# A change to a kernel

A Trainium2 kernel in Tile for eight cores. Each change is traced through the code before it is run; then its result is given, and at the end why.

## The inputs

From the reference program:

~~~python
kernel_name = 'mk_adj_resnorm_d4_adj_r2_817e0f'
~~~

The reference program's inputs, by name, type and shape, before any split over the cores:

~~~text
x: bfloat16 [2048, 256]
adj: bfloat16 [2048, 2048]
L0_gnn_W: bfloat16 [4, 64, 64]
L0_gnn_V: bfloat16 [4, 2, 64, 1]
L0_gnn_enc_bn_gamma: bfloat16 [256]
L0_gnn_enc_bn_beta: bfloat16 [256]
L0_gnn_enc_mlp_W: bfloat16 [256, 256]
L0_gnn_enc_mlp_b: bfloat16 [256]
L0_gnn_enc_mlp_bn_gamma: bfloat16 [256]
L0_gnn_enc_mlp_bn_beta: bfloat16 [256]
L0_gnn_dec_mlp_W: bfloat16 [256, 256]
L0_gnn_dec_mlp_b: bfloat16 [256]
L0_gnn_dec_mlp_bn_gamma: bfloat16 [256]
L0_gnn_dec_mlp_bn_beta: bfloat16 [256]
L1_gnn_W: bfloat16 [256, 256]
L2_gnn_Wq: bfloat16 [256, 256]
L2_gnn_bq: bfloat16 [256]
L2_gnn_Wk: bfloat16 [256, 256]
L2_gnn_bk: bfloat16 [256]
L2_gnn_Wv: bfloat16 [256, 256]
L2_gnn_bv: bfloat16 [256]
L3_gnn_W: bfloat16 [256, 256]
L3_gnn_b: bfloat16 [256]
~~~

## The kernel

This version passes the check below.

~~~python
import concourse.bass as bass
from concourse import mybir
from concourse.kernels.custom_comms.operand import get_peer_info
from concourse.libnrt import ArmIdentity
from concourse.masks import make_identity
CORES = ("core_a", "core_b", "hbm")
AF = mybir.ActivationFunctionType
OP = mybir.AluOpType
AX = mybir.AxisListType
BF = mybir.dt.bfloat16
F32 = mybir.dt.float32
I32 = mybir.dt.int32
ET = mybir.EngineType
EPS_BN = 1e-6
EPS_LN = 1e-5
EPS_DEG = 1e-8
def input_shard_spec():
    return {"x": (CORES, None), "adj": (CORES, None)}
def kernel(tc, ins, outs):
    nc = tc.nc
    groups = [list(range(8))]
    out = outs[0]
    with tc.sbuf_pool(name="sb", bufs=1) as sb:
        def tile(shape, dt, name, tag=None, bufs=1):
            return sb.tile(shape, dt, name=name, tag=tag or name, bufs=bufs)
        recv = {}
        half, quarter = ([128, 8, 256], BF), ([128, 8, 128], BF)
        for name, (shape, dt) in dict(
            f2=([128, 8, 256], BF), xw=([128, 8, 2, 4, 66], BF), st1=([128, 8, 12], F32),
            st2=([128, 8, 12], F32), h00=quarter, h01=quarter, h10=quarter, h11=quarter, st3=([128, 8, 12], F32),
            x100=quarter, x101=quarter, x110=quarter, x111=quarter,
            x2t0=half, x2t1=half, v=([128, 8, 2, 256], BF), x30=half, x31=half, o0=half, o1=half,
        ).items():
            recv[name] = tile(shape, dt, "g_" + name)
        names = list(recv)
        with tc.collective(replica_groups=groups, shared_outs=[t[120:128] if n == "f2" else t[:] for n, t in recv.items()], sems=len(names)) as cc:
            def gather(name, src, pattern="R p f -> S p R f", dst=None):
                sem = cc.sems[names.index(name)]
                dst = recv[name][:] if dst is None else dst
                inc = cc.remote_dma_broadcast_einops(dst, src, remote_sem=sem, repeat=pattern)
                cc.wait_inc(sem, inc, acquire=[dst])
                return recv[name]
            def collect(srcs, dst):
                by_place = {(a.logical, a.pa.rid): a.pa for a in (ArmIdentity(k, n=128) for k in range(128))}
                for arm in tc.SwitchCoreId([ET.Pool, ET.SP], n=128):
                    rank = arm.logical % 8
                    chip = [by_place[arm.logical - rank + r, arm.pa.rid] for r in range(8)]
                    routes = [get_peer_info(pa, chip[0]) for pa in chip]
                    if rank:
                        for name, src in srcs:
                            cc.remote_dma(recv[name][:, rank, :], src, remote_sem=cc.sems[names.index(name)], pid=routes[rank].peer_pid,
                                          routing_id=routes[rank].peer_routing_id, dma_engine_mask=routes[rank].peer_dma_mask)
                    else:
                        for c, (name, src) in enumerate(srcs):
                            nc.sync.dma_start(out=dst[:, c, 0], in_=src)
                            got = recv[name][:, 1:8, :]
                            cc.wait_inc(cc.sems[names.index(name)], sum(bin(p.peer_dma_mask).count("1") for p in routes[1:]), acquire=[got])
                            nc.sync.dma_start(out=dst[:, c, 1:8], in_=got)
            with tc.manual_schedule(engines={ET.PE, ET.DVE, ET.Activation}):
                body(tc, nc, sb, tile, ins, out, gather, recv, collect)
def body(tc, nc, sb, tile, ins, out, gather, recv, collect):
    V, S, PE, G = nc.vector, nc.scalar, nc.tensor, nc.gpsimd
    def ts(out, in0, s1, op0, s2=None, op1=None):
        if op1 is None:
            V.tensor_scalar(out=out, in0=in0, scalar1=s1, scalar2=None, op0=op0)
        else:
            V.tensor_scalar(out=out, in0=in0, scalar1=s1, scalar2=s2, op0=op0, op1=op1)
    def tt(out, a, b, op, eng=None):
        (eng or V).tensor_tensor(out=out, in0=a, in1=b, op=op)
    def stt(out, a, s, b, op0, op1):
        V.scalar_tensor_tensor(out=out, in0=a, scalar=s, in1=b, op0=op0, op1=op1)
    wl = tile([128, 2, 64], BF, "wl")
    nc.scalar.dma_start(out=wl[:], in_=ins["L0_gnn_W"][:, :, :].rearrange("(c h) d e -> (h d) c e", h=2))
    vb = tile([128, 2, 2, 64], BF, "vb")
    for hh, eng in enumerate((nc.sync, nc.scalar)):
        eng.dma_start(out=vb[hh * 64:(hh + 1) * 64].rearrange("p c k e -> p c (k e)"),
                      in_=ins["L0_gnn_V"][:, :, :, :].rearrange("(c t) k d o -> t c (k d o)", t=2)[hh:hh + 1].to_broadcast([64, 2, 128]))
    x = tile([128, 2, 256], BF, "x")
    nc.sync.dma_start(out=x[:], in_=ins["x"][:, :].rearrange("(c p) f -> p c f", p=128))
    adj = tile([128, 2, 2048], BF, "adj")
    for q in range(2):
        nc.sync.dma_start(out=adj[:, :, q * 1024:(q + 1) * 1024], in_=ins["adj"][:, q * 1024:(q + 1) * 1024].rearrange("(c p) j -> p c j", p=128))
    wnames = ["L0_gnn_enc_mlp_W", "L0_gnn_dec_mlp_W", "L1_gnn_W", "L2_gnn_Wq", "L2_gnn_Wk", "L2_gnn_Wv", "L3_gnn_W"]
    vec_names = ["L0_gnn_enc_bn_gamma", "L0_gnn_enc_bn_beta", "L0_gnn_enc_mlp_b", "L0_gnn_enc_mlp_bn_gamma",
                 "L0_gnn_enc_mlp_bn_beta", "L0_gnn_dec_mlp_b", "L0_gnn_dec_mlp_bn_gamma", "L0_gnn_dec_mlp_bn_beta",
                 "L2_gnn_bq"]
    nv = len(vec_names)
    wall = tile([128, len(wnames), 2, 256], BF, "wall")
    wload = {n: wall[:, k] for k, n in enumerate(wnames)}
    vecs = tile([16, 256], BF, "vecs")
    rows = tile([1, 2, 256], BF, "rows")
    ones = tile([128, 128], BF, "ones")
    V.memset(ones[:], 1.0)
    wv = tile([128, 2, 3, 128], BF, "wv")
    V.memset(wv[:], 0.0)
    warm = tile([128, 2], F32, "warm")
    S.activation(warm[:], ones[:, 0:2], AF.Sigmoid)
    ident = tile([128, 128], BF, "ident")
    make_identity(nc, ident[:])
    f2g = recv["f2"]
    G.memset(f2g[0:96], 0.0)
    G.memset(f2g[96:120], 0.0)
    bd = tile([128, 2, 128], BF, "bd")
    V.memset(bd[:], 0.0)
    xwo = tile([128, 2, 4, 66], BF, "xwo")
    V.memset(xwo[:, :, :, 64:66], 1.0)
    identf = tile([128, 8], F32, "identf")
    V.tensor_copy(identf[:], ident[:, 120:128])
    onecol = tile([128, 1], F32, "onecol")
    V.tensor_reduce(out=onecol[:], in_=identf[:, 4:8], axis=AX.X, op=OP.add)
    ident2 = tile([128, 128], BF, "ident2")
    ts(ident2[:], ident[:], 2.0, OP.mult)
    nmean = tile([128, 128], BF, "nmean")
    V.memset(nmean[:], -1.0 / 256.0)
    with tc.psum_pool(name="psA", bufs=1) as ps:
        def ptile(shape, dt, tag, bufs):
            return ps.tile(shape, dt, name=tag, tag=tag, bufs=bufs)
        def small(shape, dt):
            return ptile(shape, dt, "small", 2)
        def preheat(n):
            hz = small([128, 512], F32)
            for k in range(n):
                PE.matmul(hz[:], lhsT=ones[:], rhs=ones[:].unsqueeze(1).to_broadcast([128, 4, 128]), start=True, stop=True)
        preheat(6)
        px = small([128, 2, 2, 128], BF)
        for fc in range(2):
            for c in range(2):
                PE.transpose(px[:, fc, c, :], x[:, c, fc * 128:(fc + 1) * 128], ident[:])
        xt = tile([128, 2, 256], BF, "xt")
        S.copy(xt[:], px[:].rearrange("p a b c -> p a (b c)"))
        preheat(2)
        wvm = tile([128, 2, 2, 64], F32, "wvm")
        wvr = tile([128, 2, 2], F32, "wvr")
        tt(wvm[:], vb[:], wl[:].unsqueeze(2).to_broadcast([128, 2, 2, 64]), OP.mult)
        V.tensor_reduce(out=wvr[:], in_=wvm[:], axis=AX.X, op=OP.add)
        wvf = wv[:].rearrange("p a k b -> p (a k b)")
        for hh in range(2):
            rws = slice(hh * 64, (hh + 1) * 64)
            o = 120 + hh
            V.tensor_copy(wvf[rws, o:o + 387:386], wvr[rws, :, 1])
        for hh in range(2):
            rws = slice(hh * 64, (hh + 1) * 64)
            o = (1 + hh) * 128 + 124 + hh
            V.tensor_copy(wvf[rws, o:o + 387:386], wvr[rws, :, 0])
        p = small([128, 256], F32)
        for c in range(2):
            PE.matmul(p[:], lhsT=wv[:, c, 0, :], rhs=xt[:, c, :], start=(c == 0), stop=(c == 1))
        f2 = tile([128, 256], BF, "f2")
        ts(f2[:], p[:], onecol[:, 0:1], OP.add)
        gather("f2", f2[120:128], dst=f2g[120:128])
        f1 = tile([128, 4, 256], BF, "f1", "f1")
        for c in range(2):
            p = small([128, 2, 256], F32)
            for hh in range(2):
                PE.matmul(p[:, hh, :], lhsT=wv[:, c, 1 + hh, :], rhs=xt[:, c, :], start=True, stop=True)
            if c == 0:
                tt(f1[:, 0:2, :], p[:], identf[:, 0:2].unsqueeze(2).to_broadcast([128, 2, 256]), OP.add)
            else:
                for hh in range(2):
                    S.activation(f1[:, 2 + hh, :], p[:, hh, :], AF.Identity, bias=identf[:, 2 + hh:3 + hh])
        for hh in range(2):
            rws = slice(hh * 64, (hh + 1) * 64)
            V.tensor_copy(bd[rws, :, hh * 64:(hh + 1) * 64], wl[rws, :, :])
        p = small([128, 2, 2, 128], F32)
        for c in range(2):
            for fc in range(2):
                PE.matmul(p[:, c, fc, :], lhsT=xt[:, fc, c * 128:(c + 1) * 128], rhs=bd[:, fc, :], start=True, stop=True)
        S.copy(xwo[:, :, :, 0:64], p[:].rearrange("p c f (h d) -> p c (f h) d", d=64))
        xwg = gather("xw", xwo[:], pattern="R p c h d -> S p R c h d")
        V.memset(wall[:, :, 0, 0:1], 0.0)
        for n in wnames[:2]:
            nc.sync.dma_start(out=wload[n], in_=ins[n][:, :].rearrange("(c p) f -> p c f", p=128))
        for k, n in enumerate(vec_names):
            nc.sync.dma_start(out=vecs[k:k + 1, :], in_=ins[n][:].unsqueeze(0))
        for n in wnames[2:]:
            nc.sync.dma_start(out=wload[n], in_=ins[n][:, :].rearrange("(c p) f -> p c f", p=128))
        for k, n in enumerate(("L2_gnn_bv", "L3_gnn_b")):
            nc.sync.dma_start(out=rows[:, k, :], in_=ins[n][:].unsqueeze(0))
        adjt = tile([128, 16, 256], BF, "adjt")
        def adj_transpose(q, c, copy):
            p = small([128, 4, 128], BF)
            for k in range(4):
                jc = 4 * q + k
                PE.transpose(p[:, k, :], adj[:, c, jc * 128:(jc + 1) * 128], ident[:])
            copy(adjt[:, 4 * q:4 * q + 4, c * 128:(c + 1) * 128], p[:])
        et = [tile([128, 16, 256], BF, "et%d" % h) for h in range(4)]
        nm01 = tile([128, 16, 256], BF, "nm01")
        dg = [tile([128, 2, 128], BF, "dg%d" % h) for h in range(4)]
        nmax = tile([128, 4, 2], BF, "nmax")
        wrow = tile([128, 4, 2], BF, "wrow")
        mxs, zs = {}, {}
        def z_group(g):
            h, q = divmod(g, 4)
            z = ptile([128, 4, 256], F32, "z", 2)
            for k in range(4):
                jc = 4 * q + k
                PE.matmul(z[:, k, :], lhsT=f2g[:, jc // 2, (jc % 2) * 128:(jc % 2 + 1) * 128], rhs=f1[:, h, :], start=True, stop=True)
            S.activation(et[h][:, 4 * q:4 * q + 4, :], z[:], AF.Sigmoid)
        def prod(h, q, eng=None):
            sl = slice(4 * q, 4 * q + 4)
            tt(et[h][:, sl, :], et[h][:, sl, :], adjt[:, sl, :], OP.mult, eng)
        def tree(h, n, eng=None):
            if n == 8:
                mx = mxs[h] = tile([128, 8, 256], BF, "mx%d" % h, "mx", 2)
                tt(mx[:], et[h][:, 0:8, :], et[h][:, 8:16, :], OP.max, eng)
            else:
                mx = mxs[h]
                tt(mx[:, 0:n, :], mx[:, 0:n, :], mx[:, n:2 * n, :], OP.max, eng)
        pmx = {}
        def max_transpose(h):
            p = pmx[h] = small([128, 2, 128], BF)
            for c in range(2):
                PE.transpose(p[:, c, :], mxs[h][:, 0, c * 128:(c + 1) * 128], ident[:])
        def max_diag(h):
            nm = tile([128, 2], F32, "nm%d" % h)
            V.tensor_reduce(out=nm[:], in_=pmx[h][:], axis=AX.X, op=OP.max, negate=True)
            for c in range(2):
                ts(dg[h][:, c, :], ident[:], nm[:, c:c + 1], OP.mult, 0.0, OP.min)
            ts(nmax[:, h, :], nm[:], 0.0, OP.min)
        mbs = {}
        def max_bcast_mm(h):
            mbs[h] = small([128, 256], F32)
            PE.matmul(mbs[h][:], lhsT=ones[:], rhs=dg[h][:].rearrange("p c i -> p (c i)"), start=True, stop=True)
        def max_bcast_copy(h):
            mb = tile([128, 256], BF, "mb%d" % h)
            V.tensor_copy(mb[:], mbs[h][:])
            mbs[h] = mb
        def sub(h, q):
            sl = slice(4 * q, 4 * q + 4)
            tt(et[h][:, sl, :], et[h][:, sl, :], mbs[h][:].unsqueeze(1).to_broadcast([128, 4, 256]), OP.add)
        def exp_sb(h, q):
            S.activation(et[h][:, 8 * q:8 * q + 8, :], et[h][:, 8 * q:8 * q + 8, :], AF.Exp)
        def exp_ps(h, q):
            db = dg[h][:].rearrange("p c i -> p (c i)").unsqueeze(1).to_broadcast([128, 2, 256])
            z = ptile([128, 4, 256], F32, "z", 2)
            for k in range(2):
                jc = 4 * q + 2 * k
                PE.matmul(z[:, 2 * k:2 * k + 2, :], lhsT=ident[:], rhs=et[h][:, jc:jc + 2, :], start=True, stop=False)
                PE.matmul(z[:, 2 * k:2 * k + 2, :], lhsT=ones[:], rhs=db, start=False, stop=True)
            S.activation(et[h][:, 4 * q:4 * q + 4, :], z[:], AF.Exp)
        acc, nmx = [], []
        def nonedge(c, qs):
            if 0 in qs:
                nmx.append(ptile([128, 4, 66], F32, "acc", 2))
            for jc in qs:
                PE.matmul(nmx[c][:], lhsT=nm01[:, jc, c * 128:(c + 1) * 128],
                          rhs=xwg[:, jc // 2, jc % 2, :, :].rearrange("p h d -> p (h d)"), start=(jc == 0), stop=(jc == 15))
        def att(h, qs=range(4)):
            for q in qs:
                for c in range(2):
                    if len(acc) <= c:
                        acc.append(ptile([128, 4, 66], F32, "acc", 2))
                    for jc in range(4 * q, 4 * q + 4):
                        PE.matmul(acc[c][:, h, 0:65], lhsT=et[h][:, jc, c * 128:(c + 1) * 128],
                                  rhs=xwg[:, jc // 2, jc % 2, h, 0:65], start=(jc == 0), stop=(jc == 15))
        nmxs = tile([128, 2, 4, 66], F32, "nmxs")
        araw = tile([128, 2, 4, 66], F32, "araw")
        def correct(h):
            for c in range(2):
                stt(araw[:, c, h, 0:65], nmxs[:, c, h, 0:65], wrow[:, h, c:c + 1], acc[c][:, h, 0:65], OP.mult, OP.subtract)
        r = tile([128, 2, 4], F32, "r")
        flag = tile([128, 2], F32, "flag")
        xa = tile([128, 2, 4, 64], BF, "xa")
        def finish(h0, h1):
            ts(r[:, :, h0:h1], araw[:, :, h0:h1, 64], -0.5, OP.min)
            V.reciprocal(r[:, :, h0:h1], r[:, :, h0:h1])
            for c in range(2):
                tt(xa[:, c, h0:h1], araw[:, c, h0:h1, 0:64], r[:, c, h0:h1].unsqueeze(2).to_broadcast([128, h1 - h0, 64]), OP.mult)
        def edge_only(h, q, eng=None):
            sl = slice(4 * q, 4 * q + 4)
            tt(et[h][:, sl, :], et[h][:, sl, :], nm01[:, sl, :], OP.mult, eng)
        z_group(0)
        z_group(1)
        for q in range(4):
            for c in range(2):
                adj_transpose(q, c, V.tensor_copy)
            z_group(2 + q)
        prod(0, 0, G)
        for q in range(1, 4):
            prod(0, q)
        for q in range(2):
            prod(1, q, G)
        for g in range(6, 12):
            z_group(g)
        tree(0, 8)
        tree(0, 4)
        prod(1, 2)
        tree(0, 2)
        prod(1, 3)
        tree(0, 1)
        ts(nm01[:], adjt[:], 0.0, OP.is_equal)
        max_transpose(0)
        max_diag(0)
        z_group(12)
        z_group(13)
        max_bcast_mm(0)
        tree(1, 8)
        max_bcast_copy(0)
        nonedge(0, range(0, 4))
        z_group(14)
        nonedge(0, range(4, 8))
        sub(0, 0)
        tree(1, 4)
        sub(0, 1)
        tree(1, 2)
        tree(1, 1)
        z_group(15)
        for q in range(4):
            prod(2, q, G)
        for q in range(3):
            prod(3, q, G)
        nonedge(0, range(8, 16))
        nonedge(1, range(0, 8))
        max_transpose(1)
        max_diag(1)
        sub(0, 2)
        sub(0, 3)
        for q in range(2):
            exp_sb(0, q)
        exp_ps(1, 0)
        exp_ps(1, 1)
        nonedge(1, range(8, 16))
        V.tensor_copy(nmxs[:, 0], nmx[0][:])
        tree(2, 8)
        tree(2, 4)
        tree(2, 2)
        tree(2, 1)
        max_transpose(2)
        max_diag(2)
        exp_ps(1, 2)
        max_bcast_mm(2)
        ts(nm01[:], nm01[:], 0.0, OP.is_equal)
        max_bcast_copy(2)
        sub(2, 0)
        sub(2, 1)
        V.tensor_copy(nmxs[:, 1], nmx[1][:])
        exp_ps(1, 3)
        att(0)
        for q in range(4):
            edge_only(0, q, G)
        sub(2, 2)
        sub(2, 3)
        prod(3, 3)
        S.activation(wrow[:, 0:2, :], nmax[:, 0:2, :], AF.Exp)
        for q in range(2):
            exp_sb(2, q)
        tree(3, 8)
        tree(3, 4)
        tree(3, 2)
        tree(3, 1)
        att(1)
        pd = small([128, 2], F32)
        for c in range(2):
            for jc in range(16):
                PE.matmul(pd[:, c:c + 1], lhsT=adjt[:, jc, c * 128:(c + 1) * 128], rhs=ones[:, 0:1], start=(jc == 0), stop=(jc == 15))
        preheat(4)
        max_transpose(3)
        max_diag(3)
        max_bcast_mm(3)
        max_bcast_copy(3)
        sub(3, 2)
        sub(3, 3)
        dd = tile([128, 4], F32, "dd")
        ts(dd[:, 0:2], pd[:], 1.0, OP.add)
        ts(dd[:, 2:4], pd[:], EPS_DEG, OP.add)
        exp_ps(3, 0)
        exp_ps(3, 1)
        S.activation(wrow[:, 2:4, :], nmax[:, 2:4, :], AF.Exp)
        correct(0)
        correct(1)
        finish(0, 2)
        exp_sb(3, 1)
        att(2)
        preheat(2)
        for q in range(4):
            edge_only(2, q, G)
        correct(2)
        att(3)
        correct(3)
        finish(2, 4)
    with tc.psum_pool(name="psB", bufs=1, reuse_waits="tile") as ps:
        def small(shape, dt):
            return ps.tile(shape, dt, name="small", tag="small", bufs=4)
        def big(shape, dt):
            return ps.tile(shape, dt, name="big", tag="big", bufs=2)
        def wtile(shape, dt):
            return ps.tile(shape, dt, name="wt", tag="wt", bufs=1)
        hp = ps.tile([128, 512], F32, name="heat", tag="heat", bufs=1)
        def heat(n, gate=None):
            if gate is not None:
                PE.matmul(hp[0:1, 0:8], lhsT=gate.bitcast(BF)[:, 1:2], rhs=adj[:, 0, 0:8], start=True, stop=True)
            for k in range(n):
                PE.matmul(hp[:], lhsT=ident[:], rhs=adj[:, k % 2, 0:512], start=True, stop=True)
        def transposed(n):
            wt = tile([128, 2, 256], BF, "t_" + n)
            p = big([128, 2, 2, 128], BF)
            for a in range(2):
                for b in range(2):
                    PE.transpose(p[:, b, a, :], wload[n][:, a, b * 128:(b + 1) * 128], ident[:])
            S.copy(wt[:], p[:].rearrange("p a b c -> p a (b c)"))
            return wt
        def to_cols(src):
            res = []
            for fc in range(2):
                p = small([128, 2, 128], BF)
                for c in range(2):
                    PE.transpose(p[:, c, :], src[:, c, fc * 128:(fc + 1) * 128], ident[:])
                res.append(p[:].rearrange("p a b -> p (a b)"))
            return res
        def rsqrt_steps(out, var, eps, fold, name):
            n = out.shape[1]
            t = tile([128, 5, n], F32, name + "_rs")
            v, y, f, u, q = (t[:, k, :] for k in range(5))
            res = [lambda: ts(v, var, eps, OP.add) if isinstance(eps, float) else tt(v, var, eps, OP.add),
                   lambda: ts(y.bitcast(I32), v.bitcast(I32), -0.5, OP.mult, float(0x5F1FFFF9), OP.add)]
            if n > 2:
                res += [lambda: tt(u, y, y, OP.mult), lambda: tt(u, u, v, OP.mult)]
            else:
                res += [lambda k=k: stt(u[:, k:k + 1], y[:, k:k + 1], v[:, k:k + 1], y[:, k:k + 1], OP.mult, OP.mult) for k in range(n)]
            return res + [
                lambda: ts(f, y, 0.66314881, OP.mult) if fold is None else stt(f, y, 0.66314881, fold, OP.mult, OP.mult),
                lambda: stt(q, u, -2.6553948, u, OP.add, OP.mult),
                lambda: stt(out, q, 3.1702573, f, OP.add, OP.mult),
            ]
        def rsqrt(out, var, eps, fold, name):
            for step in rsqrt_steps(out, var, eps, fold, name):
                step()
        p = wtile([128, 2, 16], BF)
        for c in range(2):
            PE.transpose(p[:, c, 0:nv], vecs[0:nv, c * 128:(c + 1) * 128], ident[0:nv, 0:nv])
        vt = tile([128, 2, 16], F32, "vt")
        S.copy(vt[:, :, 0:nv], p[:, :, 0:nv])
        def vec(n):
            return vt[:, :, vec_names.index(n)]
        def bn_send(tag, srcs):
            st = tile([128, 2, 6], F32, "st_" + tag)
            for c in range(2):
                V.bn_stats(st[:, c, :], srcs[c])
            return gather(tag, st[:].rearrange("p a b -> p (a b)"))
        def bn_coef(tag, g, gamma, beta):
            mv = tile([128, 2, 2], F32, "mv_" + tag)
            sc = tile([128, 2], F32, "s_" + tag)
            nmean = tile([128, 2], F32, "nmean_" + tag)
            gv = g[:].rearrange("p r (c k) -> p c r k", c=2)
            for c in range(2):
                V.bn_aggr(mv[:, c, :], gv[:, c])
            if tag == "st3":
                heat(5, mv[:, 1, 1:2])
            steps = rsqrt_steps(sc[:], mv[:, :, 1], EPS_BN, vec(gamma), "bn_" + tag)
            for step in steps[:2]:
                step()
            ts(nmean[:], mv[:, :, 0], -1.0, OP.mult)
            for step in steps[2:]:
                step()
            t = tile([128, 2], F32, "t_" + tag)
            for c in range(2):
                stt(t[:, c:c + 1], nmean[:, c:c + 1], sc[:, c:c + 1], vec(beta)[:, c:c + 1], OP.mult, OP.add)
            return [sc[:, c:c + 1] for c in range(2)], [t[:, c:c + 1] for c in range(2)]
        def affine(dst, src, s, t):
            ts(dst[:, 0, :], src[0], s[0], OP.mult, t[0], OP.add)
            S.activation(dst[:, 1, :], src[1], AF.Identity, bias=t[1], scale=s[1])
        def linear_t(w, src, add=None):
            res = []
            for ec in range(2):
                p = small([128, 256], F32)
                if add is not None:
                    PE.matmul(p[:], lhsT=ident[:], rhs=add[:, ec, :], start=True, stop=False)
                for k in range(2):
                    PE.matmul(p[:], lhsT=w[:, k, ec * 128:(ec + 1) * 128], rhs=src[:, k, :], start=(add is None and k == 0), stop=(k == 1))
                res.append(p)
            return res
        def elu(dst, u, full, b, name):
            m = tile([128, 2, 256], F32, name + "_m", "elu_m", 1)
            e = tile([128, 2, 256], F32, name + "_e", "elu_e", 1)
            d = tile([128, 2, 256], F32, name + "_d", "elu_d", 1)
            if b is None:
                ts(m[:, 0], u[0][:], 0.0, OP.min)
                S.activation(m[:, 1], u[1][:], AF.Relu, scale=-1.0)
                bm = [-1.0, -1.0]
            else:
                ts(m[:, 0], u[0][:], b[0][:, 0:1], OP.add, 0.0, OP.min)
                S.activation(m[:, 1], u[1][:], AF.Relu, bias=b[2][:, 1:2], scale=-1.0)
                bm = [b[1][:, c:c + 1] for c in range(2)]
            heat(4)
            S.activation(e[:, 0], m[:, 0], AF.Exp)
            S.activation(e[:, 1], m[:, 1], AF.Exp, scale=-1.0)
            stt(d[:, 0], full[0][:], bm[0], m[:, 0], OP.add, OP.subtract)
            stt(d[:, 1], full[1][:], bm[1], m[:, 1], OP.add, OP.add)
            for c in range(2):
                tt(dst[:, c], d[:, c], e[:, c], OP.add)
        def bias_cols(n):
            t = tile([128, 2, 2], F32, "b_" + n)
            ts(t[:, 0, :], vec(n), -1.0, OP.add)
            ts(t[:, 1, :], vec(n), -1.0, OP.mult)
            return vec(n), t[:, 0, :], t[:, 1, :]
        xct = to_cols(xa[:].rearrange("p c h d -> p c (h d)"))
        g1 = bn_send("st1", xct)
        wenct = transposed("L0_gnn_enc_mlp_W")
        heat(1)
        p = wtile([128, 2, 128], BF)
        for c in range(2):
            PE.transpose(p[:, c, :], bd[:, c, :], ident[:])
        bdt = tile([128, 2, 128], BF, "bdt")
        S.copy(bdt[:], p[:])
        wdect = transposed("L0_gnn_dec_mlp_W")
        heat(1)
        wqt = transposed("L2_gnn_Wq")
        heat(1)
        wkt = transposed("L2_gnn_Wk")
        heat(6)
        edge_only(1, 0)
        s1, t1 = bn_coef("st1", g1, "L0_gnn_enc_bn_gamma", "L0_gnn_enc_bn_beta")
        xnt = tile([128, 2, 256], BF, "xnt")
        affine(xnt, xct, s1, t1)
        benc = bias_cols("L0_gnn_enc_mlp_b")
        bdec = bias_cols("L0_gnn_dec_mlp_b")
        u = linear_t(wenct, xnt)
        full = linear_t(wenct, xnt, xnt)
        ht = tile([128, 2, 256], BF, "ht")
        elu(ht, u, full, benc, "elu1")
        hr = tile([128, 2, 256], BF, "hr")
        hg = []
        for c in range(2):
            p = small([128, 2, 128], BF)
            for fc in range(2):
                PE.transpose(p[:, fc, :], ht[:, fc, c * 128:(c + 1) * 128], ident[:])
            (V.tensor_copy if c else S.copy)(hr[:, c, :], p[:].rearrange("p a b -> p (a b)"))
            hg.append([gather("h%d%d" % (c, f), hr[:, c, f * 128:(f + 1) * 128]) for f in range(2)])
            if c == 0:
                g2 = bn_send("st2", [ht[:, c, :] for c in range(2)])
        for q in range(1, 4):
            edge_only(1, q)
        for q in range(4):
            edge_only(3, q)
        w3t = transposed("L3_gnn_W")
        heat(6)
        s2, t2 = bn_coef("st2", g2, "L0_gnn_enc_mlp_bn_gamma", "L0_gnn_enc_mlp_bn_beta")
        w1 = wload["L1_gnn_W"]
        p = small([128, 2, 256], F32)
        for k in range(2):
            PE.matmul(p[:, k, :], lhsT=ident[:], rhs=w1[:, k, :], start=True, stop=False)
            for j in range(2):
                PE.matmul(p[:, k, :], lhsT=nmean[:], rhs=w1[:, j, :], start=False, stop=(j == 1))
        w1h = tile([128, 2, 256], BF, "w1h")
        w1l = tile([128, 2, 256], BF, "w1l")
        w1f = tile([128, 2, 256], F32, "w1f", "elu_m", 1)
        S.copy(w1h[:], p[:])
        S.copy(w1f[:], p[:])
        wm = tile([128, 3], F32, "wm")
        wvc = tile([128, 2, 256], BF, "wvc")
        bvc = tile([1, 256], BF, "bvc")
        wvl = wload["L2_gnn_Wv"]
        for k in range(2):
            S.activation(wvc[:, k, :], wvl[:, k, :], AF.Copy, scale=-1.0 / 256.0, accum_out=wm[:, k:k + 1])
        S.activation(bvc[:], rows[:, 0, :], AF.Copy, scale=-1.0 / 256.0, accum_out=wm[0:1, 2:3])
        for k in range(2):
            S.activation(wvc[:, k, :], wvl[:, k, :], AF.Identity, bias=wm[:, k:k + 1])
        S.activation(bvc[:], rows[:, 0, :], AF.Identity, bias=wm[0:1, 2:3])
        ts(flag[:], araw[:, :, 0, 64], -0.5, OP.is_lt)
        rp = tile([128, 2, 4], F32, "rp")
        stt(rp[:], r[:], -1.0, flag[:].unsqueeze(2).to_broadcast([128, 2, 4]), OP.mult, OP.mult)
        dfl = tile([128, 2, 128], BF, "dfl")
        for c in range(2):
            ts(dfl[:, c, :], ident[:], flag[:, c:c + 1], OP.mult)
        pf = wtile([128, 256], F32)
        PE.matmul(pf[:], lhsT=ones[:], rhs=dfl[:].rearrange("p c i -> p (c i)"), start=True, stop=True)
        ddi = tile([128, 4], F32, "ddi")
        steps = rsqrt_steps(ddi[:], dd[:], 0.0, None, "deg")
        for step in steps:
            step()
        t2f = tile([128, 2, 256], F32, "t2f", "f1")
        for c in range(2):
            ts(t2f[:, c, :], pf[:], t2[c], OP.mult)
        tt(w1l[:], w1f[:], w1h[:], OP.subtract)
        dsq = tile([128, 4], F32, "dsq")
        tt(dsq[:], dd[:], ddi[:], OP.mult)
        edd = tile([128, 4], F32, "edd")
        ts(edd[:], dd[:], EPS_LN, OP.mult)
        yr = tile([128, 2, 4, 64], BF, "yr")
        ac = [big([128, 4, 64], F32) for c in range(2)]
        for cj in range(2):
            for f in range(2):
                for c in range(2):
                    for h in (2 * f, 2 * f + 1):
                        for rk in range(8):
                            PE.matmul(ac[c][:, h, :], lhsT=et[h][:, 2 * rk + cj, c * 128:(c + 1) * 128],
                                      rhs=hg[cj][f][:, rk, (h % 2) * 64:(h % 2 + 1) * 64],
                                      start=(cj == 0 and rk == 0 and h == 0), stop=(cj == 1 and rk == 7), skip_group_check=True)
        for c in range(2):
            tt(yr[:, c], ac[c][:], rp[:, c, :].unsqueeze(2).to_broadcast([128, 4, 64]), OP.mult)
        p = to_cols(yr[:].rearrange("p c h d -> p c (h d)"))
        yt = tile([128, 2, 256], BF, "yt")
        u = []
        for c in range(2):
            stt(yt[:, c, :], p[c], s2[c], t2f[:, c, :], OP.mult, OP.add)
            u.append(small([128, 256], F32))
            PE.matmul(u[c][:], lhsT=bdt[:, c, :], rhs=yt[:, c, :], start=True, stop=True)
        yct = tile([128, 2, 256], BF, "yct")
        elu(yct, u, u, None, "elu2")
        u = linear_t(wdect, yct)
        full = linear_t(wdect, yct, yct)
        gt = tile([128, 2, 256], F32, "gt")
        elu(gt, u, full, bdec, "elu3")
        g3 = bn_send("st3", [gt[:, c, :] for c in range(2)])
        pw = [small([128, 256], F32) for c in range(2)]
        for c in range(2):
            for k in range(4):
                PE.matmul(pw[c][:], lhsT=xt[:, k // 2, c * 128:(c + 1) * 128], rhs=(w1h, w1l)[k % 2][:, k // 2, :],
                          start=(k == 0), stop=False)
        heat(2)
        s3, t3 = bn_coef("st3", g3, "L0_gnn_dec_mlp_bn_gamma", "L0_gnn_dec_mlp_bn_beta")
        zt = tile([128, 2, 256], BF, "zt")
        affine(zt, [gt[:, c, :] for c in range(2)], s3, t3)
        pre = []
        for c in range(2):
            p = big([128, 256], F32)
            PE.matmul(p[:], lhsT=ident[:], rhs=x[:, c, :], start=True, stop=False, skip_group_check=True)
            pre.append(p)
        for fc in range(2):
            for c in range(2):
                PE.matmul(pre[c][:, fc * 128:(fc + 1) * 128], lhsT=zt[:, fc, c * 128:(c + 1) * 128], rhs=ident[:],
                          start=False, stop=(fc == 1), skip_group_check=True)
        for c in range(2):
            for k in range(4):
                PE.matmul(pw[c][:], lhsT=zt[:, k // 2, c * 128:(c + 1) * 128], rhs=(w1h, w1l)[k % 2][:, k // 2, :],
                          start=False, stop=(k == 3))
        def ln_stats(pre, eps, fold, name, prep=None):
            mv = tile([128, 2, 2], F32, name + "_mv")
            st = tile([128, 2, 6], F32, name + "_st")
            y = tile([128, 2], F32, name + "_y")
            for c in range(2):
                if prep is not None:
                    prep(c)
                V.bn_stats(st[:, c, :], pre[c])
                if c:
                    V.bn_aggr(mv[:, 0, :], st[:, 0, :])
            V.bn_aggr(mv[:, 1, :], st[:, 1, :])
            if name == "ln1":
                heat(3)
            rsqrt(y[:], mv[:, :, 1], eps, fold, name)
            return [mv[:, c, 0:1] for c in range(2)], y
        def normalize(dst, pre, m, y):
            ts(dst, pre, m, OP.subtract, y, OP.mult)
        m, y = ln_stats([p[:] for p in pre], EPS_LN, ddi[:, 0:2], "ln1")
        x1s = tile([128, 2, 256], BF, "x1s")
        x1g = []
        for c in range(2):
            if c:
                S.activation(x1s[:, c, :], pw[c][:], AF.Identity, scale=y[:, c:c + 1])
            else:
                ts(x1s[:, c, :], pw[c][:], y[:, c:c + 1], OP.mult)
            x1g.append([gather("x1%d%d" % (c, f), x1s[:, c, f * 128:(f + 1) * 128]) for f in range(2)])
        x1q = tile([128, 2, 256], F32, "x1q")
        yq = tile([128, 2], F32, "ln1_yq")
        tt(yq[:], y[:], dd[:, 0:2], OP.mult)
        for c in range(2):
            normalize(x1q[:, c, :], pre[c][:], m[c], yq[:, c:c + 1])
        p = wtile([128, 2, 256], F32)
        for dc in range(2):
            for ec in range(2):
                PE.matmul(p[:, dc, :], lhsT=wqt[:, ec, dc * 128:(dc + 1) * 128], rhs=wkt[:, ec, :], start=(ec == 0), stop=(ec == 1))
        mqk = tile([128, 2, 256], BF, "mqk")
        S.mul(mqk[:], p[:], 1.0 / 16.0)
        bqb = tile([128, 2], BF, "bqb")
        S.copy(bqb[:], vec("L2_gnn_bq"))
        p = wtile([128, 2], F32)
        for kc in range(2):
            for ec in range(2):
                PE.matmul(p[:, kc:kc + 1], lhsT=wkt[:, ec, kc * 128:(kc + 1) * 128], rhs=bqb[:, ec:ec + 1], start=(ec == 0), stop=(ec == 1))
        gb = tile([128, 2], F32, "gb")
        S.mul(gb[:], p[:], 1.0 / 16.0)
        p = wtile([128, 256], F32)
        PE.matmul(p[:], lhsT=ones[0:1, :], rhs=rows[:, 1, :], start=True, stop=True)
        b3b = tile([128, 256], F32, "b3b")
        S.copy(b3b[:], p[:])
        heat(5)
    with tc.psum_pool(name="psC", bufs=1, reuse_waits="tile") as ps:
        def stile(shape, dt):
            return ps.tile(shape, dt, name="s", tag="s", bufs=5)
        def ttile(shape, dt):
            return ps.tile(shape, dt, name="t", tag="t", bufs=2)
        heats = []
        def heat(n, gate=None):
            if not heats:
                heats.append(ps.tile([128, 512], F32, name="heat", tag="o", bufs=1))
            if gate is not None:
                PE.matmul(heats[0][0:1, 0:8], lhsT=gate.bitcast(BF)[:, 1:2], rhs=adj[:, 0, 0:8], start=True, stop=True)
            for k in range(n):
                PE.matmul(heats[0][:], lhsT=ident[:], rhs=adj[:, k % 2, 0:512], start=True, stop=True)
        sps, nms = {}, {}
        def bias(c, q, get):
            cj, r4 = divmod(q, 2)
            p = sps[c, q] = get([128, 512], F32)
            av = adj[:, c, :].rearrange("p (r j i) -> p r j i", j=2, i=128)[:, 4 * r4:4 * r4 + 4, cj, :]
            PE.matmul(p[:], lhsT=ident2[:], rhs=av, start=True, stop=False)
        def adj_block(p, g, c, cj, start=False):
            for rk in range(8):
                PE.matmul(p[c][:], lhsT=adjt[:, 2 * rk + cj, c * 128:(c + 1) * 128], rhs=g[cj][:, rk, :],
                          start=(start and rk == 0), stop=(cj == 1 and rk == 7))
        p = [ttile([128, 256], F32) for c in range(2)]
        for c in range(2):
            PE.matmul(p[c][:], lhsT=ident[:], rhs=x1s[:, c, :], start=True, stop=False, skip_group_check=True)
        for cj, f, c in ((0, 0, 0), (0, 0, 1), (0, 1, 0), (0, 1, 1), (1, 0, 0), (1, 1, 0), (1, 0, 1), (1, 1, 1)):
            if True:
                if True:
                    for rk in range(8):
                        PE.matmul(p[c][:, f * 128:(f + 1) * 128], lhsT=adjt[:, 2 * rk + cj, c * 128:(c + 1) * 128], rhs=x1g[cj][f][:, rk, :],
                                  start=False, stop=(cj == 1 and rk == 7), skip_group_check=True)
        heat(1)
        for q in range(4):
            bias(0, q, stile)
        bias(1, 0, stile)
        heat(2)
        pre2 = tile([128, 2, 256], F32, "pre2")
        m, y = ln_stats([pre2[:, c, :] for c in range(2)], edd[:, 0:2], None, "ln2",
                        lambda c: stt(pre2[:, c, :], p[c][:], 0.0, x1q[:, c, :], OP.max, OP.add))
        x2b = tile([128, 2, 256], BF, "x2b")
        x2t = tile([128, 2, 2, 128], BF, "x2t")
        x2tg = []
        for c in range(2):
            normalize(x2b[:, c, :], pre2[:, c, :], m[c], y[:, c:c + 1])
            p = ttile([128, 2, 128], BF)
            for fc in range(2):
                PE.transpose(p[:, fc, :], x2b[:, c, fc * 128:(fc + 1) * 128], ident[:])
            (V.tensor_copy if c else S.copy)(x2t[:, c], p[:])
            x2tg.append(gather("x2t%d" % c, x2t[:, c].rearrange("p a b -> p (a b)")))
        heat(2)
        x2 = tile([128, 2, 256], F32, "x2", "gt")
        p = ttile([128, 2, 256], F32)
        for kc in range(2):
            for c in range(2):
                for k in range(2):
                    PE.matmul(p[:, kc, c * 128:(c + 1) * 128], lhsT=mqk[:, k, kc * 128:(kc + 1) * 128], rhs=x2t[:, c, k, :], start=(k == 0), stop=(k == 1))
        gtt = tile([128, 2, 256], BF, "gtt")
        for c in range(2):
            ts(gtt[:, c, :], p[:, c, :], gb[:, c:c + 1], OP.add)
        p = ttile([128, 2, 256], F32)
        for c in range(2):
            for fc in range(2):
                PE.matmul(p[:, c, :], lhsT=x2t[:, c, fc, :], rhs=wvc[:, fc, :], start=(fc == 0), stop=False)
            PE.matmul(p[:, c, :], lhsT=ones[0:1, :], rhs=bvc[:], start=False, stop=True)
        vo = tile([128, 2, 256], BF, "vo")
        S.copy(vo[:], p[:])
        nb2 = tile([128, 2], F32, "nb2")
        for c in range(2):
            stt(nb2[:, c:c + 1], m[c], -1.0, y[:, c:c + 1], OP.mult, OP.mult)
            S.activation(x2[:, c, :], pre2[:, c, :], AF.Identity, bias=nb2[:, c:c + 1], scale=y[:, c:c + 1])
        vg = gather("v", vo[:], pattern="R p c f -> S p R c f")
        pt = tile([128, 16, 2, 128], BF, "pt")
        rs = tile([128, 2], F32, "rs")
        pre = tile([128, 2, 256], F32, "pre3", "x1q")
        prs = [tile([128, 2048], BF, "pr%d" % c, "mx", 2) for c in range(2)]
        rqs = [tile([128, 4], F32, "rq%d" % c) for c in range(2)]
        mqs = [tile([128, 4], F32, "mq%d" % c) for c in range(2)]
        def score(c, q):
            cj, r4 = divmod(q, 2)
            p = sps[c, q]
            for kc in range(2):
                kv = x2tg[cj][:].rearrange("p r (k i) -> p r k i", k=2)[:, 4 * r4:4 * r4 + 4, kc, :]
                PE.matmul(p[:], lhsT=gtt[:, kc, c * 128:(c + 1) * 128], rhs=kv, start=False, stop=(kc == 1))
            V.tensor_reduce(out=mqs[c][:, q:q + 1], in_=p[:], axis=AX.X, op=OP.max)
        def row_max(c):
            nms[c] = tile([128, 1], F32, "l2nm%d" % c)
            V.tensor_reduce(out=nms[c][:], in_=mqs[c][:], axis=AX.X, op=OP.max, negate=True)
        def soft(c, q):
            S.activation(prs[c][:, q * 512:(q + 1) * 512], sps[c, q][:], AF.Exp, bias=nms[c][:, 0:1], accum_out=rqs[c][:, q:q + 1])
        fps = {}
        def flip(c, q, get):
            p = fps[c, q] = get([128, 4, 128], BF)
            for k in range(4):
                PE.transpose(p[:, k, :], prs[c][:, (4 * q + k) * 128:(4 * q + k + 1) * 128], ident[:])
        def unload(c, q):
            V.tensor_copy(pt[:, 4 * q:4 * q + 4, c, :], fps[c, q][:])
        ops = ps.tile([128, 2, 256], F32, name="o", tag="o", bufs=1)
        op = [ops[:, c, :] for c in range(2)]
        def attend(c, q):
            for k in range(4 * q, 4 * q + 4):
                cj, rk = divmod(k, 8)
                PE.matmul(op[c], lhsT=pt[:, k, c, :], rhs=vg[:, rk, cj, :], start=(k == 0), stop=(k == 15))
        def divide(c):
            V.tensor_reduce(out=rs[:, c:c + 1], in_=rqs[c][:], axis=AX.X, op=OP.add)
            V.reciprocal(rs[:, c:c + 1], rs[:, c:c + 1])
        def residual(c):
            stt(pre[:, c, :], op[c], rs[:, c:c + 1], x2[:, c, :], OP.mult, OP.add)
        mv3 = tile([128, 2, 2], F32, "ln3_mv")
        st3 = tile([128, 2, 6], F32, "ln3_st")
        y3 = tile([128, 2], F32, "ln3_y")
        xc = tile([128, 2, 256], BF, "xc")
        xct = tile([128, 2, 2, 128], BF, "xct3")
        x3s = tile([128, 2, 256], BF, "x3s")
        x3g, xws = [], []
        steps3 = [rsqrt_steps(y3[:, c:c + 1], mv3[:, c, 1:2], EPS_LN, ddi[:, 2 + c:3 + c], "ln3%d" % c) for c in range(2)]
        def ln3_stats(c):
            V.bn_stats(st3[:, c, :], pre[:, c, :])
            V.bn_aggr(mv3[:, c, :], st3[:, c, :])
        def ln3_scaled(c):
            S.copy(xc[:, c, :], pre[:, c, :])
        def ln3_flip(c, get):
            p = get([128, 2, 128], BF)
            for fc in range(2):
                PE.transpose(p[:, fc, :], xc[:, c, fc * 128:(fc + 1) * 128], ident[:])
            S.copy(xct[:, c], p[:])
        def ln3_linear(c, get):
            p = get([128, 256], F32)
            for fc in range(2):
                PE.matmul(p[:], lhsT=xct[:, c, fc, :], rhs=w3t[:, fc, :], start=(fc == 0), stop=(fc == 1))
            xws.append(p)
        x3q = tile([128, 2, 256], F32, "x3q", "pre2")
        x3h = tile([128, 2, 256], BF, "x3h")
        x3l = tile([128, 2, 256], BF, "x3l")
        yq = tile([128, 2], F32, "ln3_yq")
        def x3_residual(c):
            tt(yq[:, c:c + 1], y3[:, c:c + 1], dd[:, 2 + c:3 + c], OP.mult)
            normalize(x3q[:, c, :], pre[:, c, :], mv3[:, c, 0:1], yq[:, c:c + 1])
            stt(x3q[:, c, :], b3b[:], dsq[:, 2 + c:3 + c], x3q[:, c, :], OP.mult, OP.add)
            S.copy(x3h[:, c, :], x3q[:, c, :])
            tt(x3l[:, c, :], x3q[:, c, :], x3h[:, c, :], OP.subtract, V if c else G)
        def ln3_send(c):
            S.activation(x3s[:, c, :], xws[c][:], AF.Identity, scale=y3[:, c:c + 1])
            x3g.append(gather("x3%d" % c, x3s[:, c, :]))
        score(0, 0)
        score(0, 1)
        bias(1, 1, ttile)
        bias(1, 2, ttile)
        score(0, 2)
        score(0, 3)
        row_max(0)
        for q in range(3):
            score(1, q)
        for q in range(4):
            soft(0, q)
        bias(1, 3, stile)
        score(1, 3)
        flip(0, 0, stile)
        unload(0, 0)
        row_max(1)
        for q in range(4):
            soft(1, q)
        flip(0, 1, stile)
        attend(0, 0)
        unload(0, 1)
        flip(0, 2, stile)
        attend(0, 1)
        unload(0, 2)
        divide(0)
        flip(0, 3, stile)
        unload(0, 3)
        attend(0, 2)
        flip(1, 0, ttile)
        unload(1, 0)
        attend(0, 3)
        residual(0)
        ln3_scaled(0)
        flip(1, 1, ttile)
        unload(1, 1)
        flip(1, 2, stile)
        flip(1, 3, stile)
        unload(1, 2)
        attend(1, 0)
        unload(1, 3)
        divide(1)
        attend(1, 1)
        ln3_flip(0, stile)
        ln3_stats(0)
        for step in steps3[0]:
            step()
        attend(1, 2)
        ln3_linear(0, stile)
        attend(1, 3)
        ln3_send(0)
        x3_residual(0)
        residual(1)
        ln3_scaled(1)
        ln3_stats(1)
        ln3_flip(1, stile)
        for step in steps3[1]:
            step()
        ln3_linear(1, stile)
        ln3_send(1)
        x3_residual(1)
    with tc.psum_pool(name="psD", bufs=1, reuse_waits="tile") as ps:
        p = [ps.tile([128, 256], F32, name="big", tag="big", bufs=2) for c in range(2)]
        for c in range(2):
            adj_block(p, x3g, c, 0, start=True)
        for c in range(2):
            for a in (x3h, x3l):
                PE.matmul(p[c][:], lhsT=ident[:], rhs=a[:, c, :], start=False, stop=False)
            adj_block(p, x3g, c, 1)
        x4 = tile([128, 2, 256], BF, "x4")
        mv = tile([128, 2, 2], F32, "ln4_mv")
        st = tile([128, 2, 6], F32, "ln4_st")
        y = tile([128, 2], F32, "ln4_y")
        nb = tile([128, 1], F32, "ln4_nb")
        s0, s1 = (rsqrt_steps(y[:, c:c + 1], mv[:, c, 1:2], edd[:, 2 + c:3 + c], None, "ln4%d" % c) for c in range(2))
        V.bn_stats(st[:, 0, :], p[0][:])
        V.bn_aggr(mv[:, 0, :], st[:, 0, :])
        for step in s0[:3]:
            step()
        V.bn_stats(st[:, 1, :], p[1][:])
        s0[3]()
        s0[4]()
        V.bn_aggr(mv[:, 1, :], st[:, 1, :])
        s0[5]()
        s1[0]()
        ts(nb[:], mv[:, 0, 0:1], -1.0, OP.mult, y[:, 0:1], OP.mult)
        S.activation(x4[:, 0, :], p[0][:], AF.Identity, bias=nb[:, 0:1], scale=y[:, 0:1])
        for step in s1[1:]:
            step()
        normalize(x4[:, 1, :], p[1][:], mv[:, 1, 0:1], y[:, 1:2])
        ov = out[:, :].rearrange("(r c p) f -> p c r f", p=128, c=2)
        collect([("o%d" % c, x4[:, c, :]) for c in range(2)], ov)
~~~

## The check

Each version is built for the chip and then run in the instruction-level simulator with its race detector on. The run must end, and the outputs must be finite and agree with the reference within bounds. A version can fail by a data race, a semaphore race, a deadlock, NaN or inf, wrong values, a read of memory that it has not written, or a refusal by the build. The simulator fills memory that was never written with NaN and refuses most reads of bytes that still belong to an earlier tile. Tile gives a tile its slot at its first write; tiles of one tag take their slots in the order in which the code first writes them, while other ready work may be reordered; a deadlock over slots is found when the kernel is built.

## Change 1, to the kernel above

~~~diff
--- before.py
+++ after.py
@@ -528,10 +528,19 @@
             hg.append([gather("h%d%d" % (c, f), hr[:, c, f * 128:(f + 1) * 128]) for f in range(2)])
             if c == 0:
                 g2 = bn_send("st2", [ht[:, c, :] for c in range(2)])
-        for q in range(1, 4):
-            edge_only(1, q)
-        for q in range(4):
-            edge_only(3, q)
+        ts(flag[:], araw[:, :, 0, 64], -0.5, OP.is_lt)
+        rp = tile([128, 2, 4], F32, "rp")
+        stt(rp[:], r[:], -1.0, flag[:].unsqueeze(2).to_broadcast([128, 2, 4]), OP.mult, OP.mult)
+        dfl = tile([128, 2, 128], BF, "dfl")
+        for c in range(2):
+            ts(dfl[:, c, :], ident[:], flag[:, c:c + 1], OP.mult)
+        pf = wtile([128, 256], F32)
+        PE.matmul(pf[:], lhsT=ones[:], rhs=dfl[:].rearrange("p c i -> p (c i)"), start=True, stop=True)
+        ddi = tile([128, 4], F32, "ddi")
+        steps = rsqrt_steps(ddi[:], dd[:], 0.0, None, "deg")
+        for h, q in ((1, 1), (1, 2), (1, 3), (3, 0), (3, 1), (3, 2), (3, 3)):
+            edge_only(h, q)
+            steps.pop(0)()
         w3t = transposed("L3_gnn_W")
         heat(6)
         s2, t2 = bn_coef("st2", g2, "L0_gnn_enc_mlp_bn_gamma", "L0_gnn_enc_mlp_bn_beta")
@@ -556,22 +565,9 @@
         for k in range(2):
             S.activation(wvc[:, k, :], wvl[:, k, :], AF.Identity, bias=wm[:, k:k + 1])
         S.activation(bvc[:], rows[:, 0, :], AF.Identity, bias=wm[0:1, 2:3])
-        ts(flag[:], araw[:, :, 0, 64], -0.5, OP.is_lt)
-        rp = tile([128, 2, 4], F32, "rp")
-        stt(rp[:], r[:], -1.0, flag[:].unsqueeze(2).to_broadcast([128, 2, 4]), OP.mult, OP.mult)
-        dfl = tile([128, 2, 128], BF, "dfl")
-        for c in range(2):
-            ts(dfl[:, c, :], ident[:], flag[:, c:c + 1], OP.mult)
-        pf = wtile([128, 256], F32)
-        PE.matmul(pf[:], lhsT=ones[:], rhs=dfl[:].rearrange("p c i -> p (c i)"), start=True, stop=True)
-        ddi = tile([128, 4], F32, "ddi")
-        steps = rsqrt_steps(ddi[:], dd[:], 0.0, None, "deg")
-        for step in steps:
-            step()
         t2f = tile([128, 2, 256], F32, "t2f", "f1")
         for c in range(2):
             ts(t2f[:, c, :], pf[:], t2[c], OP.mult)
-        tt(w1l[:], w1f[:], w1h[:], OP.subtract)
         dsq = tile([128, 4], F32, "dsq")
         tt(dsq[:], dd[:], ddi[:], OP.mult)
         edd = tile([128, 4], F32, "edd")
@@ -602,11 +598,12 @@
         gt = tile([128, 2, 256], F32, "gt")
         elu(gt, u, full, bdec, "elu3")
         g3 = bn_send("st3", [gt[:, c, :] for c in range(2)])
+        tt(w1l[:], w1f[:], w1h[:], OP.subtract)
         pw = [small([128, 256], F32) for c in range(2)]
-        for c in range(2):
-            for k in range(4):
-                PE.matmul(pw[c][:], lhsT=xt[:, k // 2, c * 128:(c + 1) * 128], rhs=(w1h, w1l)[k % 2][:, k // 2, :],
-                          start=(k == 0), stop=False)
+        for w in (w1h, w1l):
+            for c in range(2):
+                for k in range(2):
+                    PE.matmul(pw[c][:], lhsT=xt[:, k, c * 128:(c + 1) * 128], rhs=w[:, k, :], start=(w is w1h and k == 0), stop=False)
         heat(2)
         s3, t3 = bn_coef("st3", g3, "L0_gnn_dec_mlp_bn_gamma", "L0_gnn_dec_mlp_bn_beta")
         zt = tile([128, 2, 256], BF, "zt")
~~~

### Trace

1. The hunks, in order.
- Hunk 1 (after the `hg` loop): the two `edge_only` loops become one seven-trip loop that also pops `steps`. The `flag`, `rp`, `dfl`, `pf`, `ddi` block moves up to stand before it. It touches `flag`, `rp`, `dfl`, `pf` (PSUM tag "wt", bufs 1), `ddi`, the "deg_rs" scratch, `et[1]` and `et[3]`.
- Hunk 2: that block leaves its old place. `tt(w1l[:], w1f[:], w1h[:], OP.subtract)` leaves its place after `t2f`.
- Hunk 3: that `tt` reappears after `bn_send("st3", ...)`. The `pw` matmuls now run all of `w1h` first, then all of `w1l`. It touches `w1f` (SBUF tag "elu_m", bufs 1), `w1h`, `w1l` and two "small" banks.

2. Hunk 1, the count of steps. Does `steps.pop(0)()` run short or leave work undone? `ddi` is `[128, 4]`, so `n` is 4 and `n > 2` holds. `res` starts with v and y (2), gains two `tt` steps for u (4), and returns three more: f, q, out (7). The pairs are (1,1), (1,2), (1,3), (3,0), (3,1), (3,2), (3,3), which is seven. Trip 1 writes v from `dd` plus 0.0, trip 4 forms `u*v`, and trip 7 writes `ddi`. The chain is complete, and the later readers `dsq`, `ln_stats` and `steps3` come after it.

3. Hunk 1, sources of the moved reads. `araw` and `r` are written by `correct` and `finish` in psA; `dd` is written there from `pd`; `ident` and `ones` come from the start. `flag` was allocated in psA and its first write is now the moved `ts`. `rp` is first read at the `yr` multiply. Every source precedes its read under the same name. The operands are SBUF ones on VectorE, except `pf`, which TensorE writes to PSUM as it must.

4. Hunk 1, slot of `pf`. Tag "wt" has one slot. Its writers in code order are `p` for `vecs`, `p` for `bd`, then `pf`, then the `mqk`, `gb` and `b3b` tiles. The `bd` tile's last reader is `S.copy(bdt[:], p[:])`, issued well before. `pf` now lives until `ts(t2f[:, c, :], pf[:], t2[c], OP.mult)`. Between those lines `transposed("L3_gnn_W")` uses "big" and `heat` uses "heat", so no other "wt" tile is asked for. On PE the `pf` matmul waits for `dfl`, whose DVE writers stand ahead of any DVE work that needs later PE output. No cycle arises here.

5. Hunk 1, `edge_only(1, q)` and `edge_only(3, q)`. They still follow `att(1)` and `att(3)`, and still come before the `ac` matmuls that read `et`. Only DVE instructions were interleaved, with disjoint tiles. Tile derives the waits from tile accesses, so the new neighbours carry their own.

6. Hunk 3, the `pw` regrouping. Does a `start` on `pw[1]` spoil the open group of `pw[0]`? Each is a separate "small" tile of 1 KiB, and the Trainium skill's PSUM page says that `first_mm` clears bits over its own 2 KiB bank only. PSUM tiles are padded to a bank, so the two are in different banks. For `w1h`, k = 0 starts on each c; the other three matmuls per c accumulate. The products are the same four: k = 0, 1 with `w1h` and `w1l`. The group is closed by the `zt` matmuls with `stop=(k == 3)`. The values are unchanged.

7. Hunks 2 and 3, the moved `tt`. Its input `w1f` is declared as `tile([128, 2, 256], F32, "w1f", "elu_m", 1)`. In `elu` stands `m = tile([128, 2, 256], F32, name + "_m", "elu_m", 1)`. Both go through `sb.tile` with tag "elu_m" and `bufs=1`, so there is one slot of 2048 bytes per partition. Question: does another holder want that slot while `w1f` still has a reader to come?

8. First writes of "elu_m" in code order: `elu1_m` (in `elu(ht, ...)`), `w1f` (by `S.copy(w1f[:], p[:])`), `elu2_m` (in `elu(yct, u, u, None, "elu2")`), `elu3_m` (in `elu(gt, ...)`).
- `elu1_m` to `w1f`: the last readers of `elu1_m` are the `stt` and `exp` lines of elu1, earlier on DVE and ACT, so the slot is freed.
- `w1f` to `elu2_m`: the release of `w1f` depends on all its accessors. Formerly these were the `S.copy` and the `tt` after `t2f`, both ahead of elu2. Now the `tt` stands after `g3 = bn_send("st3", ...)`, behind elu2 and elu3.

9. Could the scheduler move the `tt` ahead? The body runs under `tc.manual_schedule(engines={ET.PE, ET.DVE, ET.Activation})`, and `tt` with no `eng` goes to `V`, so it lies on DVE in written order. The first writer of `elu2_m` is `ts(m[:, 0], u[0][:], 0.0, OP.min)`, also DVE and earlier in that order. It needs the slot, the slot needs `w1f` released, the release needs the `tt`, and the `tt` stands behind the `ts` on the same in-order engine.

10. Does another route break the cycle? In elu2 `b is None`, so ACT's `S.activation(m[:, 1], u[1][:], AF.Relu, scale=-1.0)` could also be the first write, yet it needs the same slot. Even if the `tt` were not held by program order, it follows from data order as well: `elu3` and `g3` add nothing that frees the slot. `bufs` is 1 on both declarations, and no other slot exists under that tag.

11. Weighing. The step count, the `pf` slot and the `pw` regrouping hold. The cycle in step 9 depends on neither timing nor values: elu2's first write waits for a release that only a later DVE instruction can give. Since slot deadlocks are found when the kernel is built, the forecast is a deadlock over the single "elu_m" slot, met before any simulated run could show stale data.

Verdict before the run: it deadlocks (chance of passing: 3 in 100).

### Result

The version deadlocked.

~~~text
concourse.bass_interp.DeadlockException: Deadlock detected!
Tile elu2_m_1135 (needed by I-1138, InstTensorScalarPtr from kernel.py::65) is waiting for a slot of tag 'elu_m' of pool 'sb' (bufs=1); all of that tag's slots are held by w1f_969.
If the tiles on a line above must be live at the same time, raise bufs= for their tag or give some of them another tag.
Core 0, ins I-1144, InstActivation from kernel.py::485 deadlocked waiting for instruction I-1138, InstTensorScalarPtr from kernel.py::65 to complete in instruction I-1144
Core 0, ins I-1144, InstActivation from kernel.py::485 deadlocked waiting for instruction I-1139, InstActivation from kernel.py::478 to start in instruction I-1144
Core 0, ins I-1145, InstActivation from kernel.py::486 deadlocked waiting for instruction I-1139, InstActivation from kernel.py::478 to complete in instruction I-1145
Core 0, ins I-1145, InstActivation from kernel.py::486 deadlocked waiting for instruction I-1144, InstActivation from kernel.py::485 to start in instruction I-1145
Core 0, ins I-1146, InstTensorScalarPtr from kernel.py::71 deadlocked waiting for instruction I-1138, InstTensorScalarPtr from kernel.py::65 to complete in instruction I-1146
Core 0, ins I-1147, InstTensorScalarPtr from kernel.py::71 deadlocked waiting for instruction I-1139, InstActivation from kernel.py::478 to complete in instruction I-1147
Core 0, ins I-1147, InstTensorScalarPtr from kernel.py::71 deadlocked waiting for instruction I-1146, InstTensorScalarPtr from kernel.py::71 to start in instruction I-1147
Core 0, ins I-1148, InstTensorTensor from kernel.py::69 deadlocked waiting for instruction I-1144, InstActivation from kernel.py::485 to complete in instruction I-1148
Core 0, ins I-1148, InstTensorTensor from kernel.py::69 deadlocked waiting for instruction I-1146, InstTensorScalarPtr from kernel.py::71 to complete in instruction I-1148
Core 0, ins I-1148, InstTensorTensor from concourse/kernels
~~~

## Trying a fix

Steps 8 and 9 found this fault: the message has elu2_m_1135, needed by I-1138, waiting for the one "elu_m" slot that w1f_969 holds. The repair needs a slot free until the late subtract; "x1q" matches in size and is first written afterwards.

~~~diff
--- before.py
+++ after.py
@@ -553,5 +553,5 @@
         w1h = tile([128, 2, 256], BF, "w1h")
         w1l = tile([128, 2, 256], BF, "w1l")
-        w1f = tile([128, 2, 256], F32, "w1f", "elu_m", 1)
+        w1f = tile([128, 2, 256], F32, "w1f", "x1q", 1)
         S.copy(w1h[:], p[:])
         S.copy(w1f[:], p[:])
~~~

The order on "x1q" becomes w1f, x1q, pre3. The subtract precedes the first write of x1q on VectorE, so that slot is released in time, and elu2_m follows elu1_m directly. Both tags hold 2048 bytes per partition, so the space total stays. The new risk is a second fault behind the deadlock, in the moved `pf` block or the regrouped `pw` matmuls; the seven steps and the separate banks make that unlikely. Chance of passing: 95 in 100.

The patched version passed the check.

The run confirms that the deadlock is gone and that the rest of change 1 passes in this combination. It does not prove the moved `pf` block or the regrouped `pw` matmuls alone, and the patched version was not run on a chip. The patch cures the fault for the check and gives up no part of the change. Another place to mend is the subtract, put back ahead of elu2.

## Why change 1 failed

The rule is that a slot passes to a later tile of the tag only after the last use of the tile in it. `manual_schedule` keeps VectorE in written order, so with one slot a last reader written behind the next tile's first write there can never free it. In the passing kernel the subtract stood right after the `t2f` loop, ahead of elu2, so the slot was free in time.

On a chip. The build stops while the instructions are being ordered, so no program exists and nothing reaches a chip.

The trace in hindsight. The forecast was right, and by the cause reported; steps 8 and 9 decided it. Recounted: seven steps in the chain for `n` of 4, seven pairs in the loop, 2048 bytes for the slot, 1 KiB for each `pw` tile; all hold. One sentence of step 10 is false: data order does not hold the subtract. It reads only `w1f` and `w1h`, both written well before elu2, so without the written order on DVE it could have run ahead of elu2 and freed the slot; the cycle rests on step 9's program order alone. The last sentence of step 6, that the values are unchanged, is too strong: the four products are the same, but they are now added in another order in fp32, so the last bits may differ; the patched version's outputs agreed within the bounds. As to the ACT write of step 10, the message names I-1138 as the instruction that needs the slot, and in the part printed I-1139 from the Relu line is listed only as something others wait on. Steps 2 to 6 found no fault in the moved `flag` block and the `pw` regrouping; the patched version keeps both and passed.

To carry over. When the last read of a tile is moved later under a manual schedule, list the tiles of its tag in order of first write and find the one that must take over its slot: the next one when `bufs` is 1; when there are more slots, the next or a later one, the first that finds all the other slots of the tag still held. Check that the moved read does not now wait for that tile's first write, either because it stands behind it on the same in-order engine or through a chain of waits over other engines.
